# A change to a kernel

A Trainium2 kernel in raw Bass. Each change is traced through the code before it is run; then its result is given, and at the end why.

## The inputs

The reference program's inputs, by name, type and shape:

~~~text
x: float32 [1250, 512]
src: int32 [40000]
dst: int32 [40000]
L0_gnn_Wk: float32 [512, 256]
L0_gnn_bk: float32 [256]
L0_gnn_Wq: float32 [512, 256]
L0_gnn_bq: float32 [256]
L0_gnn_Wv: float32 [512, 256]
L0_gnn_bv: float32 [256]
L0_gnn_Wa: float32 [256, 512]
L0_gnn_ba: float32 [512]
L0_gnn_Wf: float32 [512, 512]
L0_gnn_bf: float32 [512]
L0_mix_Wq: float32 [512, 512]
L0_mix_bq: float32 [512]
L0_mix_Wk: float32 [512, 512]
L0_mix_bk: float32 [512]
L0_mix_Wv: float32 [512, 512]
L0_mix_bv: float32 [512]
L0_mix_Wo: float32 [512, 512]
L0_mix_bo: float32 [512]
L0_ffn_ln1_g: float32 [512]
L0_ffn_ln1_b: float32 [512]
L0_ffn_Wr: float32 [512, 64]
L0_ffn_codebook: float32 [64, 64]
L0_ffn_W1: float32 [64, 512, 256]
L0_ffn_b1: float32 [64, 256]
L0_ffn_W2: float32 [64, 256, 512]
L0_ffn_b2: float32 [64, 512]
L0_ffn_Ws1: float32 [512, 1024]
L0_ffn_bs1: float32 [1024]
L0_ffn_Ws2: float32 [1024, 512]
L0_ffn_bs2: float32 [512]
L0_ffn_ffln_g: float32 [512]
L0_ffn_ffln_b: float32 [512]
L0_ffn_Wf1: float32 [512, 256]
L0_ffn_bf1: float32 [256]
L0_ffn_Wf2: float32 [256, 512]
L0_ffn_bf2: float32 [512]
~~~

## The kernel

This version passes the check below. Parts that the changes do not touch are left out, as marked.

~~~python
from contextlib import ExitStack
import numpy as np
import concourse.bass as bass
from concourse import mybir
F32 = mybir.dt.float32
F32R = mybir.dt.float32r
BF16 = mybir.dt.bfloat16
F16 = mybir.dt.float16
I32 = mybir.dt.int32
U32 = mybir.dt.uint32
ALU = mybir.AluOpType
ACT = mybir.ActivationFunctionType
AX = mybir.AxisListType
N, D, P = 1250, 512, 125
T = N // P
KD = D // 128
EDGES = 40000
EC = EDGES // P
EG = 4
# ... lines 20 to 26 stand in the diff
HEADS, DK = 8, 32
E, TOPK, DFF, DSH = 64, 2, 256, 1024
R = 64
PAIRS0 = 36
NP = 52
NB_MAX = 2 * NP
NOBODY = 1 << 20
CHUNKS = [(0, 500), (500, 500), (1000, 250)]
NQ = 1280
THIRDS = [(0, 416), (416, 416), (832, 418)]
WIDE = 448
SETS = HEADS // 2 * len(THIRDS)
EB, AB, GP = 4, 5, 3
TINY = 1.2e-38
COLS = {}
for _name, _n in (("mbq", 4), ("gbq", 2), ("gbk", 2), ("ba", 4), ("bs1", 8), ("bf1", 2), ("g1", 4),
                  ("b1ln", 4), ("gf", 4), ("bfln", 4)):
    COLS[_name] = (sum(n for _, n in COLS.values()), _n)
NCOLS = sum(n for _, n in COLS.values())
ROWS = {"mbk": 0, "mbv": 1, "mbo": 2, "gbf": 3, "bs2": 4, "bf2": 5, "gbv": 6}
class Turns:
    def __init__(self, *stretches):
        self.place, self.who, self.of = {}, [], []
        for ring, base, plan in stretches:
            first = len(self.who)
            for name, consumers in plan:
                for who in consumers:
                    self.place.setdefault(name, []).append(len(self.who))
                    self.who.append(who)
                    self.of.append((ring, base, first))
    def bank(self, name, i):
        g = self.place[name][i]
        ring, base, first = self.of[g]
        return base + (g - first) % ring
    def before(self, name, i):
        g = self.place[name][i]
        ring, _, first = self.of[g]
        return g - ring if g - ring >= first else None
    def filled(self, name, i):
        return self.place[name][i] + 1
    def read(self, g):
# ... lines 68 to 76 stand in the diff
    ("gnn_v", ["dve"]),
    ("mix_o", ["dve"] * 20),
    ("moT", ["act"] * 10),
    ("mix_wo", ["dve"] * 10),
    ("gnn_qk", ["act"] * 12),
    ("gnn_v", ["dve"] * 9),
    ("cT", ["act", "dve"] * 15),
]), (6, 0, [
    ("gnn_a", ["act"] * 4), ("gnn_f", ["dve"] * 4),
    ("gnn_a", ["act"] * 4), ("gnn_f", ["dve"] * 4),
    ("gnn_a", ["act"] * 4), ("hT", ["act"] * 6), ("gnn_f", ["dve"] * 2),
    ("rT", ["act"]), ("hT", ["act"] * 2 + ["dve"] * 2), ("rT", ["act"] * 2),
    ("logit", ["dve"] * 2),
    ("hidden", ["act"] * 2),
    ("rank", ["dve"] * 2),
    ("base", ["dve"]),
    ("rank", ["dve"]),
    ("owner", ["dve"]),
    ("hidden", ["act"] * 4),
    ("list", ["dve"]),
# ... lines 97 to 113 left out
def steps_before():
    after = {"mix_q": [0] * 4 + [1, 2] * 4, "mix_kv": [1, 2, 1, 2, 2, 1, 2, 1, 2, 2] * 2,
             "mix_wo": [2, 1, 2, 1, 2, 1, 2, 1, 2, 2], "gnn_qk": [1] * 11 + [2], "gnn_v": [0] + [1] * 7 + [0] * 2}
    table, n = {}, 0
    for name in ("mix_q", "mix_kv", "mix_wo", "gnn_qk", "gnn_v"):
        for i, k in enumerate(after[name]):
# ... lines 120 to 124 left out
def parts_beside():
    parts = []
    for c, first in enumerate((8, 8, 12, 16)):
# ... lines 128 to 142 left out
def block_kernel(nc, A, out):
    ctx = ExitStack()
    with ctx:
# ... lines 146 to 151 left out
        fixed = [0]
        def keep(name, shape, dt):
            size = int(np.prod(shape[1:])) * mybir.dt.size(dt)
            off = fixed[0]
            fixed[0] += size + (-size) % 64
            return at(name, shape, dt, off)
        ident = keep("ident", [128, 128], F32)
        cols = keep("cols", [128, NCOLS], F32)
        rows = keep("rows", [128, len(ROWS), D], F32)
        XR = keep("XR", [P, T, D], F32)
        st = keep("st", [P, T, 6], F32)
        mv = keep("mv", [P, T, 2], F32)
        rs = keep("rs", [P, T], F32)
        nb = keep("nb", [P, T], F32)
        r1 = keep("r1", [P, T], F32)
        rr = keep("rr", [P, T, 2], F32)
        eps2 = keep("eps2", [P, 1], F32)
        eps = keep("eps", [P, 1], F32)
        Wr_s = keep("Wr_s", [128, KD, E], F32)
        cbT_s = keep("cbT_s", [E, E], F32)
# ... lines 172 to 177 stand in the diff
        idxs = keep("idxs", [128, 2, 1], U32)
        lst = keep("lst", [128, NP + 4], U32)
        gat = keep("gat", [128, NP + 4], U32)
        owner = keep("owner", [1, NB_MAX], I32)
        last = keep("last", [1, 1], I32)
        carry = keep("carry", [1, 4, 1], F32)
        levels = keep("levels", [1, 1], I32)
        place_f = keep("place_f", [1, GE], F32)
        place = keep("place", [1, GE], I32)
        gm = keep("gm", [P, 2, GE], F32)
        fixed[0] += (-fixed[0]) % 64
        G = fixed[0]
        def ph(name, shape, dt, kb):
            return at(name, shape, dt, G + kb * KB)
        xs = ph("xs", [P, T, D], F32, 0)
        xn = ph("xn", [P, T, D], F32, 20)
        xnT = ph("xnT", [128, KD, N], F32, 40)
        gW = ph("gW", [128, 3, KD, HEADS * DK], F32, 60)
        mW = ph("mW", [128, 3, KD, D], F32, 72)
        mWo = ph("mWo", [128, KD, D], F32, 72)
        V = ph("V", [P, T, HEADS // 2, 3, DK], F32, 80)
        qT = ph("qT", [128, KD, N], F32, 0)
# ... lines 200 to 208 left out
        moT = ph("moT", [128, KD, N], F32, 0)
        fqk = ph("fqk", [128, 2, N], F32, 20)
        qk_hi = ph("qk_hi", [128, 2, N], F32R, 0)
        qk_lo = ph("qk_lo", [128, 2, N], F32R, 10)
        e_i = ph("e_i", [P, 2, EC], I32, 96)
# ... lines 214 to 222 left out
        Cx = ph("Cx", [128, NB, N + W], F32, 116)
        C = ph("C", [P, T, NQ], F32, 20)
        aggT = ph("aggT", [128, 2, NQ], F32, 70)
        Kst = ph("Kst", [128, 4, N], F32R, 0)
        Qst = ph("Qst", [128, 4, N + 2], F32R, 96)
# ... lines 228 to 233 left out
        h1T = ph("h1T", [128, KD, N], F32, 40)
# ... lines 235 to 240 left out
        hT = ph("hT", [128, KD, N], F32, 60)
# ... lines 242 to 246 left out
        rTs = ph("rTs", [E, N], F32, 96)
# ... lines 248 to 253 left out
        combT = ph("combT", [E, N], F32, 54)
# ... lines 255 to 293 left out
        fT = ph("fT", [128, KD, N], F32, 60)
        f1T = ph("f1T", [128, 2, N], F32, 96)
        outS = ph("outS", [P, 4, D], F32, 88)
        ps = ctx.enter_context(nc.psum_tensor("ps", [128, 8 * 512], F32))
        def bank(b, n, p=128, off=0):
# ... lines 299 to 305 left out
        def sums_of(i, p0, n, w):
            return bank(6 + i % 2, w, n + p0)[p0:p0 + n]
        qk_d = nc.dram_tensor("qk_d", [2, 2, 2 * 128, N], F32, kind="Internal").ap()
        z_d = nc.dram_tensor("z_d", [N, D], F32, kind="Internal").ap()
        y_d = nc.dram_tensor("y_d", [N * TOPK, D], F32, kind="Internal").ap()
        x_in = [sem(f"x_in{i}") for i in range(5)]
        edges_in, cols_in, rows_in = sem("edges_in"), sem("cols_in"), sem("rows_in")
# ... lines 313 to 320 left out
        act_read, dve_read = sem("act_read"), sem("dve_read")
# ... lines 322 to 334 left out
        cx_zero = sem("cx_zero")
# ... lines 336 to 343 left out
        comb_made, slots_made = sem("comb_made"), sem("slots_made")
        blocks_made, base_kept, passed_made, owner_made = sem("blocks_made"), sem("base_kept"), sem("passed_made"), sem("owner_made")
        gat_made = sem("gat_made")
        zg_in = [sem(f"zg_in{u}") for u in range(2)]
        idxg_made, idxs_made = sem("idxg_made"), sem("idxs_made")
        tr_done, tr_read, h_done, h_read = sem("tr_done"), sem("tr_read"), sem("h_done"), sem("h_read")
        x_done, x_read, e_done, e_read = sem("x_done"), sem("x_read"), sem("e_done"), sem("e_read")
        y_out = [sem(f"y_out{u}") for u in range(2)]
        yt_in = [sem(f"yt_in{i}") for i in range(YB)]
        yt_used, fz_made, rz_made, xs_made = sem("yt_used"), sem("fz_made"), sem("rz_made"), sem("xs_made")
        f1_folded = sem("f1_folded")
        out_sent = [sem(f"out_sent{i}") for i in range(4)]
        blk = ctx.enter_context(nc.Block())
        def col(name, i, n=1, p=128):
            o = COLS[name][0] + i
            return cols[0:p, o:o + n]
        def row(name, n=D):
            return rows[0:P, ROWS[name], 0:n]
        PARTS = [(0, 112), (112, P)]
        @blk.sync
# ... lines 364 to 370 stand in the diff
            for name, j in ROWS.items():
                sp.dma_start(rows[:, j, :], A["rows"][j:j + 1, :].partition_broadcast(128)).then_inc(rows_in, 16)
            for j, w in enumerate(("mWkT", "mWvT")):
                sp.dma_start(mW[:, 1 + j], A[w].rearrange("(p k) n -> p k n", k=KD)).then_inc(mwkv_in, 16)
            for j, w in enumerate(("gWq", "gWk", "gWv")):
                sp.dma_start(gW[:, j], A[w].rearrange("(p k) n -> p k n", k=KD)).then_inc(gw_in, 16)
            sp.dma_start(Wr_s[:, :, :], A["Wr"].rearrange("(p k) n -> p k n", k=KD)).then_inc(small_in, 16)
            sp.dma_start(cbT_s[:, :], A["cbT"]).then_inc(small_in, 16)
            sp.dma_start(b2_s[:, :], A["b2"]).then_inc(small_in, 16)
            sp.wait_ge(filled, TURNS.filled("mix_q", 11))
            sp.dma_start(mWo[:, :, :], A["mWoT"].rearrange("(k p) n -> p k n", p=128)).then_inc(mwo_in, 16)
            sp.wait_ge(cx_made, 1)
            for i in range(4):
                sp.wait_ge(qk_out[i], 32)
            for h in range(HEADS):
                if h == 4:
                    sp.wait_ge(filled, TURNS.filled("cT", 29))
                    sp.dma_start(Wa_s[:, :, :], A["Wa"].rearrange("(k p) n -> p k n", p=128)).then_inc(waf_in, 16)
                if h >= 4:
                    sp.wait_ge(st_used, h // 2 - 1)
                for j in range(4):
                    d = h * DK
                    sp.dma_start(Kst[32 * j:32 * j + 32, h % 4, :].bitcast(F32), qk_d[1, j // 2, d:d + DK, :]).then_inc(st_in[h % 4], 16)
                    sp.dma_start(Qst[32 * j:32 * j + 32, h % 4, 0:N].bitcast(F32), qk_d[0, j % 2, d:d + DK, :]).then_inc(st_in[h % 4], 16)
            sp.wait_ge(st_used, 3)
            sp.dma_start(Wf_s[:, :, :], A["Wf"].rearrange("(p k) n -> p k n", k=KD)).then_inc(waf_in, 16)
            sp.wait_ge(att_used, SETS * T)
            sp.dma_start(Ws1_s[:, :, :], A["Ws1"].rearrange("(p k) n -> p k n", k=KD)).then_inc(ws1_in, 16)
            sp.wait_ge(filled, TURNS.filled("gnn_f", 9))
            sp.dma_start(Ws2_s[:, :, :], A["Ws2"].rearrange("(k p) n -> p k n", p=128)).then_inc(ws2_in, 16)
            sp.dma_start(b1_s[:, :], A["b1"]).then_inc(b1_in, 16)
            sp.dma_start(Wf1_s[:, :, :], A["Wf1"].rearrange("(p k) n -> p k n", k=KD)).then_inc(wf1_in, 16)
# ... lines 403 to 405 left out
            sp.dma_start(Wf2_s[:, :, :], A["Wf2"].rearrange("(p k) n -> p k n", k=2)).then_inc(wf2_in, 16)
# ... lines 407 to 412 left out
            def first_weights(e, s):
                sp.dma_start(W1[s][:, :, :], A["W1"][bass.ds(e, 1)].rearrange("e (p k) f -> p (e k) f", k=KD)).then_inc(w1_in[s], 16)
            def second_weights(e, s):
                sp.dma_start(W2[s][:, :, :], A["W2"][bass.ds(e, 1)].rearrange("e (p m) n -> p (e m) n", m=2)).then_inc(w2_in[s], 16)
# ... lines 417 to 428 left out
            with sp.If(H > PAIRS0 // 2 - 1):
                with sp.Fori(PAIRS0 // 2 - 1, H) as h:
                    group_weights(h)
            for u in range(2):
                sp.wait_ge(y_out[u], 16 * H + 16)
            y_v = y_d.rearrange("(t p k) d -> t p k d", p=P, k=TOPK)
            for t in range(T):
                if t >= YB:
                    sp.wait_ge(yt_used, t - YB + 1)
                for a, b in PARTS:
                    sp.dma_start(Yt[a:b, t % YB], y_v[t, a:b]).then_inc(yt_in[t % YB], 16)
            o_v = out.rearrange("(t p) d -> t p d", p=P)
            for t in range(T):
                sp.wait_ge(dve_read, TURNS.group_read("f2", t)[1])
                for a, b in PARTS:
                    sp.dma_start(o_v[t, a:b], outS[a:b, t % 4, :]).then_inc(out_sent[t % 4], 16)
            for i in range(4):
                sp.wait_ge(out_sent[i], 16 * len(PARTS) * len(range(i, T, 4)))
        @blk.gpsimd
        def _(gp):
# ... lines 449 to 463 stand in the diff
                nc.gpsimd.tensor_scalar(XR[:, t, :], xs[:, t, :], r1[:, t:t + 1], nb[:, t:t + 1], ALU.mult, ALU.add).then_inc(xr_set, 1)
            gp.wait_ge(ends_local, 1)
            nc.gpsimd.partition_all_reduce(ends[:, :, :].rearrange("p a g -> p (a g)"), gm[:, :, :].rearrange("p a g -> p (a g)"),
                                           P, bass.bass_isa.ReduceOp.max)
            gp.drain().then_inc(ends_made, 1)
            gp.wait_ge(act_read, TURNS.group_read("xnT", 8)[1])
            gp.wait_ge(dve_read, TURNS.group_read("xnT", 9)[1])
            nc.gpsimd.memset(vt[:, :, :, 128:129], 1.0)
            gp.drain().then_inc(consts, 1)
            gp.wait_ge(rows_in, 16 * len(ROWS))
            gp.wait_ge(xr_set, T)
            gp.wait_ge(kv_summed, 1)
            for t in range(T):
                nc.gpsimd.tensor_tensor(XR[:, t, :], XR[:, t, :], row("mbo"), ALU.add).then_inc(xr_made, 1)
            for i in range(4):
                gp.wait_ge(split_made, i + 1)
                w, m = i // 2, i % 2
                gp.dma_start(qk_d[w, 0, 128 * m:128 * m + 128, :], qk_hi[:, i % 2, :].bitcast(F32)).then_inc(qk_out[i], 16)
                gp.dma_start(qk_d[w, 1, 128 * m:128 * m + 128, :], qk_lo[:, i % 2, :].bitcast(F32)).then_inc(qk_out[i], 16)
# ... lines 483 to 518 left out
            def gather(u, idx):
                gp.indirect_dma_start(out=Zg[:, u, :], out_offset=None, in_=z_d,
                                      in_offset=bass.IndirectOffsetOnAxis(ap=idx, axis=0),
                                      bounds_check=N - 1, oob_is_err=False).then_inc(zg_in[u], 16)
            def scatter(u, idx):
                gp.indirect_dma_start(out=y_d, out_offset=bass.IndirectOffsetOnAxis(ap=idx, axis=0),
                                      in_=eo[:, u, :], in_offset=None,
                                      bounds_check=N * TOPK - 1, oob_is_err=False).then_inc(y_out[u], 16)
# ... lines 527 to 563 left out
        def _(v):
# ... lines 565 to 567 left out
            def stats(src, mvt, tiles, made):
                for t in tiles:
                    V_.bn_stats(st[:, t, :], src[:, t, :])
# ... lines 571 to 578 left out
            def normalise(dst, src, mvt, t):
                return V_.tensor_scalar(dst, src, mvt[:, t, 0:1], rs[:, t:t + 1], ALU.subtract, ALU.mult)
            V_.memset(Cx[:, 0:CX_DVE, :], 0.0)
            def x_stats(i):
                v.wait_ge(x_in[i], 16 * len(PARTS))
                stats(xs, mv, (2 * i, 2 * i + 1), ln_var)
            def x_scales(i):
                v.wait_ge(ln_std, i + 1)
                p = slice(2 * i, 2 * i + 2)
                V_.reciprocal(rs[:, p], rs[:, p])
                v.drain()
                V_.scalar_tensor_tensor(nb[:, p].unsqueeze(2), mv[:, p, 0:1], -1.0, rs[:, p].unsqueeze(2), ALU.mult, ALU.mult)
                V_.tensor_scalar(r1[:, p], rs[:, p], 1.0, None, ALU.add)
                v.drain().then_inc(rs_made, 1)
            def xnT_read(t):
                reads("xnT", t)
                V_.tensor_copy(xnT[:, :, t * P:t * P + P],
                               bank(TURNS.bank("xnT", t), 4 * P).rearrange("p (k n) -> p k n", k=4)).then_inc(dve_read, 1)
            def feature(i):
                c, m = divmod(i, KD)
                o, n = CHUNKS[c]
                v.wait_ge(feat_q, i + 1)
                V_.scalar_tensor_tensor(qT[:, m, o:o + n], eq[:, i % 2, 0:n], 1.0, rq[:, i % 2, 0:n],
                                        ALU.min, ALU.add).then_inc(qT_made, 1)
# ... lines 603 to 621 stand in the diff
            V_.tensor_reduce(gm[:, 0, :], by_group, axis=AX.X, op=ALU.max)
            V_.tensor_reduce(gm[:, 1, :], by_group, axis=AX.X, op=ALU.min)
            v.drain()
# ... lines 625 to 630 stand in the diff
            feature(1)
            xnT_read(7)
            v.wait_ge(ends_made, 1)
            V_.scalar_tensor_tensor(key[:, :].rearrange("p (g j) -> p g j", j=EG), ends[:, 1, :].unsqueeze(2).to_broadcast([P, GE, EG]),
                                    float(NB), key[:, :].rearrange("p (g j) -> p g j", j=EG), ALU.mult, ALU.add)
            V_.tensor_scalar(place_f[:, :], ends[0:1, 1, :], -1.0, None, ALU.mult)
            V_.tensor_tensor(gm[0:1, 0, :], ends[0:1, 0, :], ends[0:1, 1, :], ALU.add)
            v.drain()
            V_.tensor_copy(place[:, :], place_f[:, :])
            V_.tensor_reduce(gm[0:1, 1, 0:1], gm[0:1, 0, :], axis=AX.X, op=ALU.max)
            v.drain()
            V_.tensor_scalar(gm[0:1, 1, 1:2], gm[0:1, 1, 0:1], 3277.0, 65536.0, ALU.mult, ALU.add)
            v.drain()
            V_.tensor_copy(levels[:, :], gm[0:1, 1, 1:2])
            v.drain()
            V_.tensor_single_scalar(levels[:, :], levels[:, :], 16, ALU.logical_shift_right)
            v.drain().then_inc(levels_made, 1)
            def one_hots(s, k):
                V_.tensor_tensor(ohA[:, s, :, :], iotaL[:, :, :], low[:, bass.ds(k, EG)].unsqueeze(1).to_broadcast([P, 128, EG]), ALU.is_equal)
                for j in range(EG):
                    i = V_.tensor_scalar(ohB[:, s, j, :], iotaW[:, :], key[:, bass.ds(k + j, 1)], None, ALU.is_equal)
                i.then_inc(oh_made, 1)
            def add_counts(b, o):
                V_.tensor_tensor(Cx[:, :, bass.ds(o, W)], Cx[:, :, bass.ds(o, W)],
                                 bank(b, WN).rearrange("p (q r) -> p q r", q=NB), ALU.add).then_inc(c_read, 1)
            offsets = []
            def offset(g):
                if g % 8 == 0:
                    offsets.extend(nc.values_load_multi_w_load_instructions(
                        place[0:1, g:g + 8], engines=[mybir.EngineType.DVE], min_val=0, max_val=N,
                        skip_runtime_bounds_check_because="the lowest sender of the group, which is under N")[1])
                return offsets[g]
            def counted_before(name, i, part=slice(None)):
                for g in STEPS[name, i][part]:
                    if g:
                        o = offset(g - 1)
                        v.wait_ge(c_sum, g)
                        if g >= 2:
                            v.wait_ge(c_read, g - 1)
                        add_counts(CB + (g - 1) % 2, o)
                    if g + 2 < GE:
                        one_hots((g + 2) % SLOTS, EG * (g + 2))
            one_hots(0, 0)
            one_hots(1, EG)
# ... lines 675 to 681 stand in the diff
            v.wait_ge(rows_in, 16 * len(ROWS))
            v.wait_ge(consts, 2)
            v.wait_ge(qT_made, 12)
            for t in range(T):
                counted_before("mix_kv", 2 * t, slice(0, 1))
                reads("mix_kv", 2 * t)
                V_.tensor_tensor(tk[:, t % 2, :], bank(TURNS.bank("mix_kv", 2 * t), D, P), row("mbk"), ALU.add).then_inc(tk_made, 1)
                if t >= 2:
                    v.wait_ge(kv_used, t - 1)
                counted_before("mix_kv", 2 * t, slice(1, None))
                counted_before("mix_kv", 2 * t + 1, slice(0, 1))
                reads("mix_kv", 2 * t + 1)
                V_.tensor_tensor(vt[:, t % 2, :, 0:128], bank(TURNS.bank("mix_kv", 2 * t + 1), D, P).rearrange("p (k n) -> p k n", k=KD),
                                 row("mbv").rearrange("p (k n) -> p k n", k=KD), ALU.add).then_inc(dve_read, 2)
                v.wait_ge(ek_made, t + 1)
                V_.scalar_tensor_tensor(kf[:, t % 2, :], ek[:, t % 2, :], 1.0, kf[:, t % 2, :], ALU.min, ALU.add).then_inc(kf_made, 1)
                counted_before("mix_kv", 2 * t + 1, slice(1, None))
            v.wait_ge(kv_summed, 1)
            V_.memset(kvb[:, :, :], 0.0)
            v.drain()
            for p in range(KD):
                src = ps[:, (4 + p // 2) * 512 + (p % 2) * 129:(4 + p // 2) * 512 + (p % 2) * 129 + 129]
                for j in range(2):
                    a = 64 * j
                    V_.tensor_copy(kvb[a:a + 64, p, a:a + 64], src[a:a + 64, a:a + 64])
                    V_.tensor_copy(kvb[a:a + 64, p, 128 + j:129 + j], src[a:a + 64, 128:129])
# ... lines 708 to 715 left out
            for t in range(T):
# ... lines 717 to 725 left out
                for i in range(2):
                    V_.tensor_tensor(mo[:, t, 256 * i:256 * i + 256].rearrange("p (k h d) -> p k h d", k=2, h=2),
                                     pairs[i][:, :, 0:128].rearrange("p k (h d) -> p k h d", h=2),
                                     zt[:, t % 2, 4 * i:4 * i + 4].rearrange("p (k h) -> p k h", k=2).unsqueeze(3).to_broadcast([P, 2, 2, 64]),
# ... lines 730 to 756 left out
            L = v.value_load(levels[0:1, 0:1], min_val=1, max_val=N // W + 1)
            with v.If(L > 1):
                with v.Fori(1, L) as l:
                    v.drain()
                    V_.tensor_scalar(key[:, :], key[:, :], -float(WN), None, ALU.add)
                    V_.tensor_scalar(place_f[:, :], place_f[:, :], float(W), float(N), ALU.add, ALU.min)
# ... lines 763 to 765 left out
                    with v.Fori(0, GE) as g:
                        o = v.value_load(place[0:1, bass.ds(g, 1)], min_val=0, max_val=N)
# ... lines 768 to 783 left out
            def keep_heads(i, step):
# ... lines 785 to 795 left out
                elif step == 2:
                    v.drain()
                    V_.transpose(rden[:, 0:w32].rearrange("p (b q) -> p b q", q=32),
                                 dens[:, 0:nb].unsqueeze(2).to_broadcast([128, nb, 32]))
# ... lines 800 to 808 left out
            for n in range(SETS * T):
# ... lines 810 to 813 left out
                V_.tensor_tensor(att[:, n % AB, :, 0:w], es[:, n % EB, :, 0:w], C[:, s, o:o + w].unsqueeze(1).to_broadcast([P, 2, w]), ALU.mult).then_inc(att_made, 1)
# ... lines 815 to 818 left out
            def spread(src, mvt, t, made):
                V_.bn_stats(st[:, t, :], src)
# ... lines 821 to 823 left out
            def norm_tile(dst, src, mvt, t, std):
# ... lines 825 to 827 left out
                return normalise(dst, src, mvt, t)
# ... lines 829 to 863 left out
            for k, M in ((0, M1), (1, M2)):
                V_.tensor_tensor(M[:, :, :], iotaE[:, :].unsqueeze(1).to_broadcast([P, T, E]),
                                 sm[:, 3 + k, :].unsqueeze(2).to_broadcast([P, T, E]), ALU.is_equal)
# ... lines 867 to 896 left out
            V_.tensor_tensor(rankS[:, :, :], rankS[:, :, :], base_s[:, 0:E].unsqueeze(1).to_broadcast([P, T, E]), ALU.add)
# ... lines 898 to 921 left out
            V_.tensor_tensor(slots[:, :, 0, :], iotaQ[:, :].unsqueeze(1).to_broadcast([P, TOPK * T, NP]),
                             posh[:, 1, :].unsqueeze(2).to_broadcast([P, TOPK * T, NP]), ALU.is_equal)
            V_.tensor_tensor(rowhot[:, :, :], iotaR[:, :].unsqueeze(1).to_broadcast([P, TOPK * T, 128]),
                             posh[:, 0, :].unsqueeze(2).to_broadcast([P, TOPK * T, 128]), ALU.is_equal)
            v.drain()
            for j in range(2):
                V_.tensor_tensor(slots[:, :, 1 + j, :], slots[:, :, 0, :], idh[:, j, :].unsqueeze(2).to_broadcast([P, TOPK * T, NP]), ALU.mult)
# ... lines 929 to 936 left out
            V_.tensor_tensor(prob[:, :, :], M1[:, :, :], wtop[:, :, 0:1].to_broadcast([P, T, E]), ALU.mult)
            V_.tensor_tensor(tmpr[:, :, :], M2[:, :, :], wtop[:, :, 1:2].to_broadcast([P, T, E]), ALU.mult)
# ... lines 939 to 988 left out
            def output(t):
                reads("f2", t)
                v.wait_ge(xs_made, t + 1)
                if t >= 4:
                    v.wait_ge(out_sent[t % 4], 16 * len(PARTS) * (t // 4))
                V_.tensor_tensor(outS[:, t % 4, :], bank(TURNS.bank("f2", t), D, P), XR[:, t, :], ALU.add).then_inc(dve_read, 1)
            def weighed(tiles, k):
                for t in tiles:
                    if k == 0:
                        v.wait_ge(yt_in[t % YB], 16 * len(PARTS) * (t // YB + 1))
# ... lines 999 to 1009 left out
            for g, tiles in enumerate(NORMS):
                weighed(tiles, 0)
                if g >= 2:
                    if g != 3:
                        scales(g - 1)
                    if g == 5:
                        for t in range(2):
                            output(t)
                weighed(tiles, 1)
                stats(HM, mv, tiles, f_var)
                if g == 0:
                    scales(0)
                if g == 2:
                    for t in (8, 9):
                        shared_sum(t)
                    scales(2)
            scales(5)
            for t in range(2, T):
                output(t)
        @blk.scalar
        def _(a):
# ... lines 1031 to 1040 stand in the diff
            def xnT_read(t):
                reads("xnT", t)
                S_.copy(xnT[:, :, t * P:t * P + P], bank(TURNS.bank("xnT", t), 4 * P).rearrange("p (k n) -> p k n", k=4)).then_inc(act_read, 1)
            def x_norm(i):
                a.wait_ge(rs_made, i + 1)
                for t in (2 * i, 2 * i + 1):
                    S_.activation(xn[:, t, :], xs[:, t, :], ACT.Identity, bias=nb[:, t:t + 1], scale=rs[:, t:t + 1]).then_inc(xn_made, 1)
            def features(i):
                c, m = divmod(i, KD)
                n = CHUNKS[c][1]
                reads("mix_q", i)
                if i >= 2:
                    a.wait_ge(qT_made, i - 1)
                b = bank(TURNS.bank("mix_q", i), n)
                S_.activation(eq[:, i % 2, 0:n], b, ACT.Exp, bias=col("mbq", m))
                S_.activation(rq[:, i % 2, 0:n], b, ACT.Relu, bias=col("mbq", m)).then_inc(act_read, 1)
# ... lines 1057 to 1068 stand in the diff
            x_norm(3)
            a.wait_ge(cols_in, 16)
# ... lines 1071 to 1082 stand in the diff
                a.wait_ge(tk_made, t + 1)
                if t >= 2:
                    a.wait_ge(kf_made, t - 1)
                    a.wait_ge(kv_used, t - 1)
                S_.activation(ek[:, t % 2, :], tk[:, t % 2, :], ACT.Exp)
                S_.activation(kf[:, t % 2, :], tk[:, t % 2, :], ACT.Relu).then_inc(ek_made, 1)
            for t in range(T):
                reads("moT", t)
                S_.copy(moT[:, :, t * P:t * P + P], bank(TURNS.bank("moT", t), 4 * P).rearrange("p (k n) -> p k n", k=4)).then_inc(act_read, 1)
            for i in range(4):
                for c, (o, n) in enumerate(CHUNKS):
                    reads("gnn_qk", 3 * i + c)
                    if i >= 2 and c == 0:
                        a.wait_ge(split_made, i - 1)
                    S_.activation(fqk[:, i % 2, o:o + n], bank(TURNS.bank("gnn_qk", 3 * i + c), n), ACT.Identity,
                                  bias=col("gbq" if i < 2 else "gbk", i % 2)).then_inc(act_read, 1)
            for u in range(0, 30, 2):
                t, part = divmod(u, 3)
                n = 128 * (4, 4, 2)[part]
                reads("cT", u)
                S_.copy(C[:, t, 512 * part:512 * part + n], bank(TURNS.bank("cT", u), n, P)).then_inc(act_read, 1)
            for n in range(SETS * T):
# ... lines 1105 to 1108 left out
                S_.activation(es[:, n % EB, :, 0:w], scores_of(n, w), ACT.Exp, scale=float(DK) ** -0.5).then_inc(s_exp, 1)
            def hidden_agg(c):
                o, n = CHUNKS[c]
                for m in range(KD):
                    i = KD * c + m
                    reads("gnn_a", i)
                    S_.activation(h1T[:, m, o:o + n], bank(TURNS.bank("gnn_a", i), n), ACT.Relu, bias=col("ba", m)).then_inc(act_read, 1)
            hidden_agg(0)
            def std_tile(mvt, t, var, done):
                a.wait_ge(var, t + 1)
                S_.activation(rs[:, t:t + 1], mvt[:, t, 1:2], ACT.Sqrt, bias=eps[:, :]).then_inc(done, 1)
            def both_stds(t):
                a.wait_ge(y_var, t + 1)
                S_.activation(rr[:, t, 0:1], mv[:, t, 1:2], ACT.Sqrt, bias=eps[:, :])
                S_.activation(rr[:, t, 1:2], mv[:, t, 1:2], ACT.Sqrt, bias=eps2[:, :], scale=1.0 + 1e-5).then_inc(y_std, 1)
            def keep_sum(t):
                a.wait_ge(z_made, t + 1)
                S_.activation(XR[:, t, :], XR[:, t, :], ACT.Identity, bias=nb[:, t:t + 1], scale=r1[:, t:t + 1]).then_inc(xy_kept, 1)
            def hT_read(t):
                reads("hT", t)
                S_.copy(hT[:, :, t * P:t * P + P], bank(TURNS.bank("hT", t), KD * P).rearrange("p (k n) -> p k n", k=KD)).then_inc(act_read, 1)
            def rT_read(c):
                o, n = CHUNKS[c]
                reads("rT", c)
                S_.activation(rTs[:, o:o + n], bank(TURNS.bank("rT", c), n, E), ACT.Identity, bias=rb_s[:, :]).then_inc(act_read, 1)
# ... lines 1134 to 1147 left out
            for k in range(KD):
                i = S_.activation(hT[:, k, 0:500], hT[:, k, 0:500], ACT.Identity, bias=col("b1ln", k), scale=col("g1", k))
            i.then_inc(hT_scaled, 1)
            a.wait_ge(gap_made, 1)
            S_.activation(sm[:, 1, :], sm[:, 2, :], ACT.Exp).then_inc(gap_exp, 1)
            def shared_hidden(i):
# ... lines 1154 to 1157 left out
                for k in range(2):
                    j = S_.activation(hsT[:, c % 2, 2 * g + k, :], bank(TURNS.bank("hidden", i), 250, 128, 250 * k), ACT.Silu, bias=col("bs1", 2 * g + k))
# ... lines 1160 to 1165 left out
            for c, tiles in enumerate(((0, 4), (4, 4), (8, 2))):
                reads("combT", c)
                S_.copy(combT[:, tiles[0] * P:(tiles[0] + tiles[1]) * P], bank(TURNS.bank("combT", c), tiles[1] * P, E)).then_inc(act_read, 1)
            shared_hidden(7)
            def hidden_turned(p, u):
                a.wait_ge(x_done, p + 1)
                at_least(a, e_done, p - 1)
                for m in range(2):
                    for j in range(2):
                        i = S_.activation(ehT[:, u, m, R * j:R * j + R], bank(3, R, 128, DFF * u + 128 * m + R * j), ACT.Silu,
                                          bias=b1T[:, m, 2 * p + j:2 * p + j + 1] if isinstance(p, int) else b1T[:, m, bass.ds(2 * p + j, 1)])
                i.then_inc(x_read, 1)
            def result(p, g, u):
                a.wait_ge(e_done, p + 1)
                at_least(a, y_out[u], 16 * g)
                S_.copy(eo[:, u, :], bank(4 + u, D)).then_inc(e_read, 1)
# ... lines 1182 to 1196 left out
            def f_read(t):
                reads("fT", t)
                S_.copy(fT[:, :, t * P:t * P + P], bank(TURNS.bank("fT", t), KD * P).rearrange("p (k n) -> p k n", k=KD)).then_inc(act_read, 1)
            def f1_read(c):
                for m in range(2):
                    i = 2 * c + m
                    reads("f1", i)
                    S_.activation(f1T[:, m, 2 * c * P:2 * c * P + 2 * P], bank(TURNS.bank("f1", i), 2 * P), ACT.Silu, bias=bf1F[:, m:m + 1]).then_inc(act_read, 1)
            def table(function, i):
                S_.activation(spare[:, i:i + 1], eps[0:1, :], function)
            def stds(g):
                p = slice(NORMS[g][0], NORMS[g][-1] + 1)
                a.wait_ge(f_var, g + 1)
                S_.activation(rs[:, p], mv[:, p, 1], ACT.Sqrt, bias=eps[:, :]).then_inc(f_std, 1)
            def normed(g):
                a.wait_ge(rz_made, g + 1)
                for t in NORMS[g]:
                    if t >= 4:
                        a.wait_ge(filled, TURNS.filled("fT", t - 4))
                    S_.activation(fz[:, t % 4, :], HM[:, t, :], ACT.Identity, bias=nb[:, t:t + 1], scale=rs[:, t:t + 1]).then_inc(fz_made, 1)
# ... lines 1217 to 1233 left out
        def _(pe):
# ... lines 1235 to 1241 left out
            def read_by_now(name, i):
                who, count = TURNS.group_read(name, i)
                pe.wait_ge(act_read if who == "act" else dve_read, count)
            def x_transposed(tiles):
                for t in tiles:
                    pe.wait_ge(xn_made, t + 1)
                    b = turn("xnT", t)
                    for k in range(KD):
                        i = nc.tensor.transpose(bank(b, P, 128, k * P), xn[:, t, k:D:KD], ident[0:P, 0:P])
                    i.then_inc(filled, 1)
            pe.wait_ge(consts, 1)
            x_transposed(range(4))
            read_by_now("xnT", 2)
            read_by_now("xnT", 3)
            pe.wait_ge(mwq_in, 16)
            def counts(s, b):
                for j in range(EG):
                    i = MM(bank(b, WN), ohA[:, s, :, j], ohB[:, s, j, :], start=j == 0, stop=j == EG - 1)
                i.then_inc(c_sum, 1)
            def count_after(name, i):
                for g in STEPS[name, i]:
                    pe.wait_ge(oh_made, g + 1)
                    if g >= 2:
                        pe.wait_ge(c_read, g - 1)
                    counts(g % SLOTS, CB + g % 2)
            for c, (o, n) in enumerate(CHUNKS):
                if c:
# ... lines 1269 to 1274 stand in the diff
                    i.then_inc(filled, 1)
                    count_after("mix_q", KD * c + m)
                    if c == 0 and m:
                        x_transposed((2 * m + 2, 2 * m + 3))
            pe.wait_ge(mwkv_in, 32)
            def sum_kv(t):
                pe.wait_ge(kf_made, t + 1)
                read_by_now("mix_kv", 2 * t + 1)
                for p in range(KD):
                    i = MM(bank(4 + p // 2, 129, 128, (p % 2) * 129), kf[:, t % 2, p * 128:p * 128 + 128], vt[:, t % 2, p, :],
                           start=t == 0 and p % 2 == 0, stop=t == T - 1 and p % 2 == 1, skip_group_check=True)
# ... lines 1286 to 1293 stand in the diff
                    i.then_inc(filled, 1)
                    count_after("mix_kv", 2 * t + w)
                if t:
                    sum_kv(t - 1)
            sum_kv(T - 1)
            pe.drain().then_inc(kv_summed, 1)
            pe.wait_ge(small_in, 48)
            pe.wait_ge(cols_in, 16)
            b = turn("rb", 0)
            for k in range(KD):
                i = MM(bank(b, 1, E), Wr_s[:, k, :], col("b1ln", k), start=k == 0, stop=k == KD - 1)
            i.then_inc(filled, 1)
            def graph_v(t):
                b = turn("gnn_v", t)
                for k in range(KD):
                    i = MM(bank(b, HEADS * DK, P), xnT[:, k, t * P:t * P + P], gW[:, 2, k, :], start=k == 0, stop=k == KD - 1)
                i.then_inc(filled, 1)
                count_after("gnn_v", t)
            pe.wait_ge(gw_in, 48)
# ... lines 1313 to 1321 left out
            for t in range(T):
                read_by_now("mix_o", 2 * t + 1)
# ... lines 1324 to 1328 left out
            for t in range(T):
                read_by_now("moT", t)
# ... lines 1331 to 1335 left out
            for i in range(4):
                for c, (o, n) in enumerate(CHUNKS):
                    b = turn("gnn_qk", 3 * i + c)
                    for k in range(KD):
                        j = MM(bank(b, n), gW[:, i // 2, k, (i % 2) * 128:(i % 2) * 128 + 128], xnT[:, k, o:o + n], start=k == 0, stop=k == KD - 1)
# ... lines 1341 to 1345 left out
            L = pe.value_load(levels[0:1, 0:1], min_val=1, max_val=N // W + 1)
# ... lines 1347 to 1353 left out
            for u in range(30):
                t, part = divmod(u, 3)
                b = turn("cT", u)
                for j in range((4, 4, 2)[part]):
                    i = nc.tensor.transpose(bank(b, 128, P, 128 * j), Cx[:, 4 * part + j, P * t:P * t + P], ident[:, :])
                i.then_inc(filled, 1)
            for u in range(26, 30):
                read_by_now("cT", u)
# ... lines 1362 to 1398 left out
            for c, (o, n) in enumerate(CHUNKS):
# ... lines 1400 to 1408 left out
                for t in range(o // P, (o + n) // P):
                    b = turn("gnn_f", t)
                    for k in range(KD):
                        if t == o // P:
                            read_by_now("gnn_a", KD * c + k)
# ... lines 1414 to 1416 left out
            def router(c, t):
                o, n = CHUNKS[c]
                read_by_now("hT", t)
# ... lines 1420 to 1427 left out
            read_by_now("rT", 2)
# ... lines 1429 to 1445 left out
            def shared_rows(t, third):
                if third == 0:
                    if t == 0:
                        pe.wait_ge(ws2_in, 16)
                    read_by_now("hidden", 4 * (t // 2) + 3)
# ... lines 1451 to 1496 left out
            for c, (t0, n) in enumerate(((0, 4), (4, 4), (8, 2))):
# ... lines 1498 to 1502 left out
            read_by_now("combT", 2)
            read_by_now("hidden", 6)
            read_by_now("list", 0)
# ... lines 1506 to 1586 left out
            def f1(c):
                read_by_now("fT", 2 * c + 1)
# ... lines 1589 to 1593 left out
            def f2(c):
                read_by_now("f1", 2 * c + 1)
# ... lines 1596 to 1605 left out
            for c in range(1, T // 2):
                f_transposed(c)
                if c == 1:
                    read_by_now("shared", 9)
# ... lines 1610 to 1612 left out
def kernel(**inputs):
# ... lines 1614 to 1620 left out
    cols = np.concatenate([
# ... lines 1622 to 1627 left out
    arrays = {
        "x": g["x"], "cols": cols, "rows": rows,
        "src": g["src"].reshape(EC, P).T, "dst": g["dst"].reshape(EC, P).T,
# ... lines 1631 to 1637 left out
    A = {k[3:]: nc.dram_tensor(k, a.shape, mybir.dt.from_np(a.dtype), kind="ExternalInput").ap() for k, a in arrays.items()}
    out = nc.dram_tensor("out_dram", (N, D), F32, kind="ExternalOutput").ap()
    block_kernel(nc, A, out)
    r = run_bass_kernel_spmd(nc, [arrays], core_ids=[0])
    return r.results[0]["out_dram"]
~~~

## The check

Each version is built for the chip and then run in the instruction-level simulator with its race detector on. The run must end, and the outputs must be finite and agree with the reference within bounds. A version can fail by a data race, a semaphore race, a deadlock, NaN or inf, wrong values, a read of memory that it has not written, or a refusal by the build. The simulator fills memory that was never written with NaN and refuses most reads of bytes that still belong to an earlier tile.

## Change 1, to the kernel above

~~~diff
--- before.py
+++ after.py
@@ -20,7 +20,7 @@
 GE = EC // EG
 W = 20
 NB = 10
-CX_DVE = 3
+CX_DVE, CX_ACT = 3, 2
 CB = 6
 WN = W * NB
 SLOTS = 3
@@ -68,9 +68,11 @@
         return self.who[g], self.who[:g + 1].count(self.who[g])
     def group_read(self, name, i):
         return self.read(self.place[name][i])
-TURNS = Turns((6, 0, [
+TURNS = Turns((8, 0, [
     ("xnT", ["act", "dve"] * 2), ("mix_q", ["act"] * 2), ("xnT", ["act", "dve"]), ("mix_q", ["act"]),
-    ("xnT", ["act", "dve"]), ("mix_q", ["act"]), ("xnT", ["act", "dve"]), ("mix_q", ["act"] * 8),
+    ("xnT", ["act", "dve"]), ("mix_q", ["act"]), ("xnT", ["act", "dve"]),
+]), (6, 0, [
+    ("mix_q", ["act"] * 8),
 ]), (4, 0, [
     ("mix_kv", ["dve"] * 20),
     ("rb", ["dve"]),
@@ -172,6 +174,7 @@
         b2_s = keep("b2_s", [E, D], F32)
         rb_s = keep("rb_s", [E, 1], F32)
         spare = keep("spare", [1, 12], F32)
+        zero = keep("zero", [128, 1], F32)
         counted = keep("counted", [1, 2], F32)
         wtop = keep("wtop", [P, T, TOPK], F32)
         idxg = keep("idxg", [128, 2, 1], U32)
@@ -364,7 +367,7 @@
         def _(sp):
             x_v = A["x"].rearrange("(t p) d -> p t d", p=P)
             for i in range(5):
-                if i == 3:
+                if i == 2:
                     sp.dma_start(mW[:, 0], A["mWqT"].rearrange("(p k) n -> p k n", k=KD)).then_inc(mwq_in, 16)
                 for a, b in PARTS:
                     sp.dma_start(xs[a:b, 2 * i:2 * i + 2, :], x_v[a:b, 2 * i:2 * i + 2, :]).then_inc(x_in[i], 16)
@@ -449,15 +452,16 @@
             nc.gpsimd.memset(ident[:, :], 0.0)
             nc.gpsimd.memset(eps[:, :], 1e-5)
             nc.gpsimd.memset(eps2[:, :], 1e-10)
+            nc.gpsimd.memset(zero[:, :], 0.0)
             gp.drain()
             nc.gpsimd.affine_select(out=ident[:, :], in_=ident[:, :], compare_op=ALU.not_equal, fill=1.0,
                                     base=0, pattern=[[-1, 128]], channel_multiplier=1)
             gp.drain().then_inc(consts, 1)
+            nc.gpsimd.memset(Cx[:, CX_DVE:NB - CX_ACT, :], 0.0)
             nc.gpsimd.iota(iotaW[:, :], pattern=[[1, NB], [NB, W]], base=0, channel_multiplier=0,
                            allow_small_or_imprecise_dtypes=True)
             nc.gpsimd.iota(iotaL[:, :, :], pattern=[[1, 128], [0, EG]], base=0, channel_multiplier=0,
                            allow_small_or_imprecise_dtypes=True)
-            nc.gpsimd.memset(Cx[:, CX_DVE:, :], 0.0)
             gp.drain().then_inc(cx_zero, 1)
             for t in range(T):
                 gp.wait_ge(rs_made, t // 2 + 1)
@@ -603,19 +607,13 @@
             for i in range(2):
                 x_stats(i)
                 x_scales(i)
-            x_stats(2)
-            xnT_read(1)
-            x_scales(2)
-            xnT_read(3)
-            x_stats(3)
-            x_stats(4)
-            x_scales(3)
-            x_scales(4)
             v.wait_ge(edges_in, 16 * 2 * len(PARTS))
             V_.tensor_single_scalar(e_h[:, 0, :], e_i[:, 0, :], 7, ALU.logical_shift_right)
             V_.tensor_single_scalar(e_h[:, 1, :], e_i[:, 0, :], 127, ALU.bitwise_and)
             V_.tensor_copy(e_f[:, 1, :], e_i[:, 1, :])
             v.drain()
+            xnT_read(1)
+            xnT_read(3)
             V_.tensor_copy(e_f[:, 0, :], e_h[:, 0, :])
             V_.tensor_copy(low[:, :], e_h[:, 1, :])
             by_group = e_f[:, 1, :].rearrange("p (g j) -> p g j", j=EG)
@@ -625,6 +623,12 @@
             V_.tensor_scalar(gm[:, 1, :], gm[:, 1, :], -1.0, None, ALU.mult)
             V_.scalar_tensor_tensor(key[:, :], e_f[:, 1, :], float(NB), e_f[:, 0, :], ALU.mult, ALU.add)
             v.drain().then_inc(ends_local, 1)
+            x_stats(2)
+            x_scales(2)
+            x_stats(3)
+            x_stats(4)
+            x_scales(3)
+            x_scales(4)
             xnT_read(5)
             v.wait_ge(xr_set, T)
             feature(0)
@@ -675,7 +679,7 @@
             feature(2)
             xnT_read(9)
             feature(3)
-            v.wait_ge(cx_zero, 1)
+            v.wait_ge(cx_zero, 2)
             for i in range(4, 12):
                 counted_before("mix_q", i)
                 feature(i)
@@ -1031,10 +1035,6 @@
             S_ = nc.scalar
             def reads(name, i):
                 a.wait_ge(filled, TURNS.filled(name, i))
-            for j, w in enumerate(("src", "dst")):
-                for p0, p1 in PARTS:
-                    a.dma_start(e_i[p0:p1, j, :], A[w][p0:p1, :]).then_inc(edges_in, 16)
-            a.dma_start(cols[:, :], A["cols"]).then_inc(cols_in, 16)
             def x_std(i):
                 a.wait_ge(ln_var, i + 1)
                 S_.activation(rs[:, 2 * i:2 * i + 2].unsqueeze(2), mv[:, 2 * i:2 * i + 2, 1:2], ACT.Sqrt, bias=eps[:, :]).then_inc(ln_std, 1)
@@ -1057,12 +1057,17 @@
                 a.drain().then_inc(feat_q, 1)
             a.wait_ge(consts, 1)
             S_.activation(spare[:, 0:1], eps[0:1, :], ACT.Sqrt, bias=eps[0:1, :])
+            for j, w in enumerate(("src", "dst")):
+                for p0, p1 in PARTS:
+                    a.dma_start(e_i[p0:p1, j, :], A[w][p0:p1, :]).then_inc(edges_in, 16)
+            a.dma_start(cols[:, :], A["cols"]).then_inc(cols_in, 16)
+            S_.copy(Cx[:, NB - CX_ACT:, :].rearrange("p q n -> p (q n)"), zero[:, :].to_broadcast([128, CX_ACT * (N + W)])).then_inc(cx_zero, 1)
             for i in range(2):
                 x_std(i)
                 x_norm(i)
             xnT_read(0)
+            xnT_read(2)
             x_std(2)
-            xnT_read(2)
             x_norm(2)
             x_std(3)
             x_std(4)
@@ -1071,12 +1076,13 @@
             a.wait_ge(ends_local, 1)
             features(0)
             features(1)
+            x_norm(4)
             xnT_read(4)
-            x_norm(4)
             features(2)
             xnT_read(6)
+            features(3)
             xnT_read(8)
-            for i in range(3, 12):
+            for i in range(4, 12):
                 features(i)
             a.wait_ge(qT_made, 12)
             for t in range(T):
@@ -1269,6 +1275,8 @@
                     read_by_now("xnT", (0, 6, 8)[c])
                     read_by_now("xnT", (0, 7, 9)[c])
                 for m in range(KD):
+                    if c == 1:
+                        read_by_now("mix_q", (2, 2, 2, 3)[m])
                     b = turn("mix_q", KD * c + m)
                     for k in range(KD):
                         i = MM(bank(b, n), mW[:, 0, k, m * 128:m * 128 + 128], xnT[:, k, o:o + n], start=k == 0, stop=k == KD - 1)
@@ -1286,8 +1294,8 @@
                 i.then_inc(kv_used, 1)
             for t in range(T):
                 for w in range(2):
-                    if t < 2:
-                        read_by_now("mix_q", 8 + 2 * t + w)
+                    if t == 0:
+                        read_by_now("mix_q", 10 + w)
                     b = turn("mix_kv", 2 * t + w)
                     for k in range(KD):
                         i = MM(bank(b, D, P), xnT[:, k, t * P:t * P + P], mW[:, 1 + w, k, :], start=k == 0, stop=k == KD - 1)
~~~

### Trace

1. Hunks in order.
- Constants: `CX_ACT = 2` is added.
- `TURNS`: the first stretch becomes ring 8 over xnT 0..9 and mix_q 0..3. mix_q 4..11 moves to a new ring-6 stretch.
- `zero` [128, 1] is added to the fixed area.
- sync: the `mWqT` load moves from i == 3 to i == 2.
- gpsimd: `zero` is memset; the Cx memset narrows to slabs 3..7 and goes before the iotas.
- DVE: edge work moves ahead of `x_stats(2)`; xnT_read(1) and (3) move inside it; the wait becomes `cx_zero` 2.
- ACT: edge and cols DMAs move after the `consts` wait; a copy zeroes Cx slabs 8..9; the order of xnT_read, x_norm and features changes.
- PE: `read_by_now("mix_q", (2, 2, 2, 3)[m])` is added at c == 1; mix_kv guards shrink to t == 0 with mix_q 10 + w.

2. Bank map. Groups: xnT0..3 are g0..3 (banks 0..3), mix_q0,1 g4,5 (4,5), xnT4,5 g6,7 (6,7), mix_q2 g8 (0), xnT6,7 g9,10 (1,2), mix_q3 g11 (3), xnT8,9 g12,13 (4,5). The second stretch starts at g14: mix_q4..9 take banks 0..5 and mix_q10,11 take 0,1. PE issues `x_transposed(range(4))`, then mix_q0, mix_q1, xnT4,5, mix_q2, xnT6,7, mix_q3, xnT8,9. That is the plan's order, so `filled` (place + 1) matches. The total group count is unchanged, so later `filled` numbers do not move.

3. Are read counts true to the reading engine's order? ACT by plan: xnT0=1, xnT2=2, mix_q0=3, mix_q1=4, xnT4=5, mix_q2=6, xnT6=7, mix_q3=8, xnT8=9. The ACT code runs xnT_read(0), (2), features(0), (1), xnT_read(4), features(2), xnT_read(6), features(3), xnT_read(8). The new `features(3)` line makes these agree. DVE reads 1, 3, 5, 7, 9, also in plan order. The Trainium skill's PSUM page states that the ScalarE and VectorE queues are strict FIFO, and the increment rides on the reading instruction itself.

4. Bank reuse inside the first stretch: `before` gives g − 8. mix_q2 needs xnT0, xnT6 needs xnT1, xnT7 needs xnT2, mix_q3 needs xnT3, xnT8 needs mix_q0, xnT9 needs mix_q1. The body of `turn` is left out; its use of `before` is taken from the class. Even without it, xnT0..3 are covered by `read_by_now("xnT", 2)` and `("xnT", 3)`.

5. Where the stretches meet, `before` returns None for g14..g19. mix_q4 in bank 0 follows mix_q2: closed by the new wait, act_read 6. mix_q5 in bank 1 follows xnT6 and mix_q6 in bank 2 follows xnT7: closed by `read_by_now("xnT", (0, 6, 8)[c])` and `(0, 7, 9)[c]`. mix_q7 in bank 3 follows mix_q3: closed by index 3, act_read 8. mix_q8 and mix_q9 in banks 4, 5 follow xnT8, xnT9: the same lines at c == 2. mix_q10 and 11 have g14 and g15 as predecessors.

6. Do xnT4,5 in banks 6,7 meet the counts, which use `CB + g % 2` = 6, 7? `steps_before` gives mix_q `[0] * 4 + [1, 2] * 4`, so the first count follows mix_q4. By then PE has waited on xnT6 (act 7, past xnT4) and xnT7 (dve 4, past xnT5). No collision.

7. mix_kv in banks 0..3, with sums in 4,5. mix_kv0 follows mix_q10 and mix_kv1 follows mix_q11, both waited. mix_kv2 and 3 follow mix_q6 and 7, which ACT reads before mix_q10. Banks 4,5 last held mix_q8 and 9, also earlier in ACT's order. Dropping the t == 1 guards loses nothing.

8. Can the new order lock up? DVE: stats 0,1; edges; xnT1, xnT3; ends_local; stats 2; scales 2. edges_in comes from ACT DMAs behind `consts` 1 only, which gpsimd raises without waiting on either. xnT_read(3) needs filled 4, hence xn_made 4, hence x_norm(1), hence rs_made 2: all earlier. ACT then reads xnT0 and xnT2 and waits ln_var 3, which DVE reaches after ends_local. x_norm(3) needs rs_made 4; DVE's x_scales(3) needs ln_std 4 from x_std(3), issued earlier on ACT.

9. Further round: features(0), features(1), x_norm(4) need mix_q0,1 and rs_made 5. xnT_read(4) and DVE's xnT_read(5) need PE's xnT4,5 with xn_made 6, given by x_norm(2). features(2) needs qT_made 1; DVE's feature(0) follows xr_set 10, which needs rs_made 5. features(3) needs qT_made 2, from feature(1), ahead of xnT_read(7). xnT8 on PE needs xn_made 9, given by x_norm(4), and act_read 3. features(4) needs qT_made 3 from feature(2), which needs feat_q 3. mix_q7's wait on act 8 needs features(3), not mix_q7 itself. No cycle appears.

10. qT (20000 bytes) lies over xs. feature(3) writes bytes 15000..17000, hitting xs tiles 7 and 8. It waits feat_q 4, raised after `a.drain()` in features(3), behind x_norm(4). feature(2) writes 10000..12000, tiles 4,5, read by x_norm(2), earlier. Gpsimd's reads end by xr_set 10; DVE's stats precede on its own queue with ln_std and rs handshakes between.

11. Edge hazards: e_h is drained before `e_f[:, 0, :]` is copied; xnT reads slip in after that drain. key reads e_f after the later `v.drain()`, which stands. ends_local still rides on a drain.

12. Cx: DVE memsets 0..2, gpsimd 3..7, ACT 8..9: all ten slabs. `cx_zero` gets one increment from a gpsimd drain and one from the ACT copy itself, so 2 can only mean both. The first `add_counts` lies behind that wait. Does `one_hots` read the iotas too early? The iotas precede the same gpsimd drain, and XR tiles with xr_set come after it; DVE waits xr_set T first.

13. The ACT copy: output 2 × 1270 contiguous elements per partition, input `zero` broadcast with step 0, both fp32 in SBUF, under the 64K free-dim limit. `zero` is memset before a drain and `consts`, which ACT awaits. Any table set holds copy, as the Trainium skill's ScalarE page says of cheap functions.

14. Space: the visible fixed tensors, rounded to 64, sum to 42624 bytes with `zero`. Cx ends at 118784 + 50800 = 169584 past G, so 212208 against about 208 KiB. That leaves about 600 bytes. Other tensors' offsets are left out, so a taller one cannot be excluded; growth is 64 bytes.

15. The `mWqT` load only moves earlier into its own region (72 to 80 KB), apart from xs and xn. PE still waits mwq_in. cols is still guarded by cols_in 16.

16. Weighing: no fault is found. The riskiest new access is mix_q4 overwriting bank 0 after mix_q2 with no `before`; `read_by_now("mix_q", (2, 2, 2, 3)[m])` closes it. Residual doubt is the unseen aliases and the tight space. The forecast is a pass.

Verdict before the run: it passes the check (chance of passing: 87 in 100).

### Result

The version passed the check.

## Why change 1 passed

A near version failed with a data race:

~~~text
PsumBankConflict: PSUM bank conflict (core 0): PE WRITE(ps) and the earlier Activation READ(ps) both use PSUM bank 4, partitions 0-31, and nothing orders them: the earlier instruction is Activation instruction #27 and engine PE is only synchronized with Activation instructions through #25.
Prior Instruction I-4666 : ACT Activation out=[dt.float32@rq_89_set:[[1000, 128], [1, 500]]] in=[dt.float32@ps_set+2048:[[4096, 128], [1, 500]], dt.float32@cols_50_set:[[38, 128], [1, 1]], 1, 0] func=ActivationFunctionType.Relu  update:S[act_read]++1
[cut]
~~~

From that version to this one:

~~~diff
--- before.py
+++ after.py
@@ -1073,12 +1073,12 @@
             x_std(4)
             x_norm(3)
-            x_norm(4)
-            xnT_read(4)
             a.wait_ge(cols_in, 16)
             a.wait_ge(ends_local, 1)
             features(0)
             features(1)
+            x_norm(4)
+            xnT_read(4)
+            features(2)
             xnT_read(6)
-            features(2)
             features(3)
             xnT_read(8)
~~~

It could most easily have broken where ACT's reading order meets `read`, which turns a group into a count of that engine's reads in plan order. xnT8 (g12) reuses bank 4 from mix_q0 (g4), eight groups earlier in the ring, and mix_q0 is ACT read 3 in the plan: xnT0, xnT2, mix_q0. Here ACT runs `xnT_read(0)`, `xnT_read(2)`, `features(0)`, so `act_read` 3 means that bank 4 has been read.

The near version ran `xnT_read(4)` before `features(0)`. Count 3 then came from xnT4, and mix_q0's Relu made it 4. The message fits: the read is a Relu into rq at `ps_set+2048`, which is bank 4 (4 × 512), instruction #27, with PE synchronized only through #25. Counting ACT's printed instructions, five DMAs included, gives #25 as `xnT_read(4)` and #27 as that Relu. The PE write is likely xnT8's transpose, since the message does not name it.

This version puts `xnT_read(4)` after `features(1)` and `features(2)` before `xnT_read(6)`, which matches the plan. The rule is in the code: a count names a group only if the engine reads in the order of `TURNS`. The body of `turn` is not printed.

On a chip. No chip run of this version is shown, and a pass in the simulator leaves that open.

The trace in hindsight. Step 3 decided it: it lists ACT's plan counts and finds the code in that order, and step 4 gives xnT8 its need of mix_q0. Step 14's sum recounts to 42624. Step 16 ranks mix_q4 over mix_q2 as riskiest; that wait holds, but `read_by_now("xnT", (0, 6, 8)[c])` already demands act_read 7, past mix_q2's 6, and among the new c == 1 waits just index 3, for mix_q7, adds an ACT count. Step 4 inferred the left-out body of `turn`, and step 14 rested on left-out offsets. The pass settles for this check the doubts about space and unseen aliases.

To carry over. When reads are moved on an engine whose counting semaphore stands for positions in a plan, recount that engine's reads in code order against the plan, then check each bank reuse that waits on such a count.
